# A change to a kernel

A Trainium2 kernel in raw Bass for eight cores. Each change is traced through the code before it is run; then its result is given, and at the end why.

## The inputs

From the reference program:

~~~python
kernel_name = 'mk_seq_preln_d1_jaxref_1024_773b11'
def setup_inputs(seed: int = 0):
    np.random.seed(seed)
    _w = jnp.asarray
    def _L0_attn_setup():
        import jax, jax.numpy as jnp
        import numpy as np
        key = jax.random.key(seed)
        ks = jax.random.split(key, 5)
        B, T, D = (4, 4096, 1024)
        x = jax.random.normal(ks[0], (B, T, D), dtype=jnp.float32)
        Wqkv = jax.random.normal(ks[1], (D, 3 * D), dtype=jnp.float32) * D ** (-0.5)
        bqkv = jax.random.normal(ks[2], (3 * D,), dtype=jnp.float32) * 0.02
        Wout = jax.random.normal(ks[3], (D, D), dtype=jnp.float32) * D ** (-0.5)
        bout = jax.random.normal(ks[4], (D,), dtype=jnp.float32) * 0.02
        return {'x': x, 'Wqkv': Wqkv, 'bqkv': bqkv, 'Wout': Wout, 'bout': bout}
    _L0_attn_in = _L0_attn_setup()
    def _L0_ffn_setup():
        import jax, jax.numpy as jnp
        import numpy as np
        LN_EPS = 1e-05
        def layer_norm(x, g, b):
            mu = jnp.mean(x, axis=-1, keepdims=True)
            var = jnp.mean(jnp.square(x - mu), axis=-1, keepdims=True)
            return (x - mu) * jax.lax.rsqrt(var + LN_EPS) * g + b
        def ternary_quant(w):
            scale = 1.0 / jnp.clip(jnp.mean(jnp.abs(w)), 1e-05)
            wq = jnp.clip(jnp.round(w * scale), -1.0, 1.0) / scale
            return w + jax.lax.stop_gradient(wq - w)
        key = jax.random.key(seed)
        ks = jax.random.split(key, 3)
        dim, hidden = (1024, 4096)
        B, S = (8, 1024)
        x = jax.random.normal(ks[0], (B, S, dim), dtype=jnp.float32)
        w1 = jax.random.normal(ks[1], (hidden, dim), dtype=jnp.float32) * 0.02
        w2 = jax.random.normal(ks[2], (dim, hidden), dtype=jnp.float32) * 0.02
        return {'x': x, 'ln1_g': jnp.ones((dim,), jnp.float32), 'ln1_b': jnp.zeros((dim,), jnp.float32), 'w1': w1, 'b1': jnp.zeros((hidden,), jnp.float32), 'ln2_g': jnp.ones((hidden,), jnp.float32), 'ln2_b': jnp.zeros((hidden,), jnp.float32), 'w2': w2, 'b2': jnp.zeros((dim,), jnp.float32)}
    _L0_ffn_in = _L0_ffn_setup()
    _d = {
        "L0_attn_x": _L0_attn_in["x"],
        "L0_attn_Wqkv": _L0_attn_in["Wqkv"],
        "L0_attn_bqkv": _L0_attn_in["bqkv"],
        "L0_attn_Wout": _L0_attn_in["Wout"],
        "L0_attn_bout": _L0_attn_in["bout"],
        "L0_ffn_ln1_g": _L0_ffn_in["ln1_g"],
        "L0_ffn_ln1_b": _L0_ffn_in["ln1_b"],
        "L0_ffn_w1": _L0_ffn_in["w1"],
        "L0_ffn_b1": _L0_ffn_in["b1"],
        "L0_ffn_ln2_g": _L0_ffn_in["ln2_g"],
        "L0_ffn_ln2_b": _L0_ffn_in["ln2_b"],
        "L0_ffn_w2": _L0_ffn_in["w2"],
        "L0_ffn_b2": _L0_ffn_in["b2"],
    }
    _x0 = _d["L0_attn_x"]
    _d["L0_attn_x"] = jax.random.normal(jax.random.fold_in(jax.random.key(seed), 1), (8, 4096, 1024), dtype=_x0.dtype)
    del _x0
    return _d
~~~

## The kernel

This version passes the check below. Parts that the changes do not touch are left out, as marked.

~~~python
import numpy as np
import ml_dtypes
from contextlib import ExitStack
from itertools import islice
import concourse.bass as bass
import concourse.mybir as mybir
from concourse.bass_utils import run_bass_kernel_spmd
F32 = mybir.dt.float32
BF16 = mybir.dt.bfloat16
FP8 = mybir.dt.float8e4
I8 = mybir.dt.int8
AF = mybir.ActivationFunctionType
ALU = mybir.AluOpType
AX = mybir.AxisListType
D = 1024
H = 4096
E3 = 3 * D
EPS = 1e-5
C_BQ = 0
C_G1 = 8
C_B1L = 16
C_B1F = 24
C_G2 = 56
C_B2L = 88
N_COLS = 120
NQ1 = 20
NK = 3
class Sem:
    def __init__(self, nc, es, name):
        self.h = es.enter_context(nc.semaphore(name))
        self.name = name
        self.n = 0
    def inc(self, inst, k=1):
        inst.then_inc(self.h, k)
        self.n += k
        return inst
def build_program(T):
    NT = T // 128
    NG = NT // 4
    nc = bass.Bass("TRN2", target_bir_lowering=False)
    x_d = nc.dram_tensor("x", [T, D], F32, kind="ExternalInput").ap()
    wqkv_d = nc.dram_tensor("wqkv", [D, E3], F32, kind="ExternalInput").ap()
    wout_d = nc.dram_tensor("wout", [D, D], F32, kind="ExternalInput").ap()
    w1t_d = nc.dram_tensor("w1t", [D, H], F32, kind="ExternalInput").ap()
    w2t_d = nc.dram_tensor("w2t", [H, D], F32, kind="ExternalInput").ap()
    cols_d = nc.dram_tensor("cols", [128, N_COLS], F32, kind="ExternalInput").ap()
    bkv_d = nc.dram_tensor("bkv", [1, 2 * D], F32, kind="ExternalInput").ap()
    bout_d = nc.dram_tensor("bout", [1, D], F32, kind="ExternalInput").ap()
    b2_d = nc.dram_tensor("b2", [1, D], F32, kind="ExternalInput").ap()
    out_d = nc.dram_tensor("out", [T, D], F32, kind="ExternalOutput").ap()
    x2_d = nc.dram_tensor("x2scr", [T, D], F32, kind="Internal").ap()
    zs_d = nc.dram_tensor("zscr", [4 * 128, 8 * 512], BF16, kind="Internal").ap()
# ... lines 53 to 58 left out
    def sb(name, shape, dtype):
        return es.enter_context(nc.sbuf_tensor(name, shape, dtype))
    with nc.sbuf_tensor("z1T", [128, 8 * T], BF16) as z1T:
        pass
    with nc.sbuf_tensor("hold_z", [128, 4 * T], F32) as hold_z:
# ... lines 64 to 72 left out
    onesf = sb("onesf", [128, 128], F32)
    cols = sb("cols_sb", [128, N_COLS], F32)
    gb4 = sb("gb4", [128, 128], BF16)
    cst = sb("cst", [128, 4], F32)
# ... lines 77 to 84 left out
    def sbA(name, shape, dtype):
        return esA.enter_context(nc.sbuf_tensor(name, shape, dtype))
# ... lines 87 to 90 left out
    with nc.sbuf_tensor("kb4", [128, 4 * D], F32) as kb4:
        pass
    wq = sbA("wq", [128, 8 * D], BF16)
    with nc.sbuf_tensor("hold_o", [128, 3 * D], F32) as hold_o:
# ... lines 95 to 98 left out
    with nc.sbuf_tensor("brow", [1, 2 * D], F32) as brow:
        pass
    wst = sbA("wst", [128, 4 * 1024], F32)
# ... lines 102 to 107 left out
    def sbB(name, shape, dtype):
        return esB.enter_context(nc.sbuf_tensor(name, shape, dtype))
# ... lines 110 to 123 left out
    def sbC(name, shape, dtype):
        return esC.enter_context(nc.sbuf_tensor(name, shape, dtype))
# ... lines 126 to 141 left out
    tps = p1.enter_context(nc.psum_tensor("tps", [128, D], BF16))
    mis = p1.enter_context(nc.psum_tensor("mis", [128, 512], F32))
    kvps = [p1.enter_context(nc.psum_tensor(f"kvps{i}", [128, D], F32)) for i in range(3)]
    p1.close()
    p2 = ExitStack()
    q0ps = p2.enter_context(nc.psum_tensor("q0ps", [128, 512], F32))
    p2.enter_context(nc.psum_tensor("pad_mis2", [128, 512], F32))
    q1ps = p2.enter_context(nc.psum_tensor("q1ps", [128, 512], F32))
    zps = p2.enter_context(nc.psum_tensor("zps", [128, 1024], BF16))
    patt = [p2.enter_context(nc.psum_tensor(f"patt{i}", [128, D], F32)) for i in range(2)]
# ... lines 152 to 154 left out
    y1p0 = p3.enter_context(nc.psum_tensor("y1p0", [128, 512], F32))
    p3.enter_context(nc.psum_tensor("pad_mis3", [128, 512], F32))
    y1p1 = p3.enter_context(nc.psum_tensor("y1p1", [128, 512], F32))
    y2x = p3.enter_context(nc.psum_tensor("y2x", [128, 512], F32))
    y2p = [p3.enter_context(nc.psum_tensor(f"y2p{i}", [128, D], F32)) for i in range(2)]
    p3.close()
    y1p = [y1p0, y1p1]
    def S(name):
        return Sem(nc, es, name)
    xl = [S(f"xl{i}") for i in range(4)]
    wl = [S(f"wl{i}") for i in range(4)]
# ... lines 166 to 169 left out
    kwl = [S(f"kwl{i}") for i in range(8)]
    vwl = [S(f"vwl{i}") for i in range(8)]
    wql = S("wql"); wol = [S(f"wol{i}") for i in range(2)]
    idl = S("idl"); coll = S("coll"); bkl = S("bkl"); bkm = S("bkm"); bkd = S("bkd"); boutl = S("boutl")
    b2l = S("b2l"); sell = S("sell")
    cini = S("cini"); gbd = S("gbd")
    bnd = S("bnd"); lsd = S("lsd"); h1d = S("h1d"); tpd = S("tpd"); hev = S("hev")
    kvm = S("kvm"); kve = S("kve"); knd = S("knd"); pd = S("pd"); acd = S("acd")
    wca = S("wca"); mrd = S("mrd"); mmm = S("mmm"); msc = S("msc"); q1d = S("q1d")
    kvf = S("kvf"); q0e = S("q0e"); wsd = S("wsd")
    qmm = S("qmm"); qrd = S("qrd"); nad = S("nad"); qnm = S("qnm"); qns = S("qns")
# ... lines 181 to 190 left out
             + [hold_z[:, (12 + q) * D:(13 + q) * D] for q in range(4)])
    NHELD = len(holds)
    held_at = {NQ1 - NHELD + q: holds[q] for q in range(NHELD)}
    held = list(held_at)
    rounds = held[7:9] + held[:4] + held[9:] + held[4:7]
    wseq = ([("m1", i) for i in range(32) if i not in held_at] + [("m1", i) for i in held]
            + [("m2", i) for i in range(12)])
    m2s = iter(range(12, 32))
    q1s = iter(range(NQ1 - NHELD))
    for k in range(NHELD):
        wseq += [("h1", rounds[k])] + [("m2", i) for i in islice(m2s, 2)]
        if k % 2 == 1:
            wseq.append(("q1", next(q1s)))
    wseq += [("m2", i) for i in m2s] + [("q1", i) for i in q1s]
    NW = len(wseq)
    wstep = [min(NK + i // 3, NT - 1) for i in range(NW)]
    of_step = [[i for i in range(NW) if wstep[i] == j] for j in range(NT)]
    wload = [i for i in range(NW) if wseq[i][0] != "h1"]
    load_of = {i: n for n, i in enumerate(wload)}
    ring_of = {}
    for i in wload:
        if not (wseq[i][0] == "m1" and wseq[i][1] in held_at):
            ring_of[i] = len(ring_of) % 4
    round_seq = [i for i, w in enumerate(wseq) if w[0] in ("q1", "h1")]
    round_no = {i: n for n, i in enumerate(round_seq)}
    round_pos = {w[1]: i for i, w in enumerate(wseq) if w[0] in ("q1", "h1")}
    m1_last = max(i for i, w in enumerate(wseq) if w[0] == "m1")
    m2_last = max(i for i, w in enumerate(wseq) if w[0] == "m2")
    STEP_M1 = wstep[m1_last] + 1
    STEP_M2 = wstep[m2_last] + 1
    assert sorted(round_pos) == list(range(NQ1)) and sum(w[0] == "m2" for w in wseq) == 32
    assert wstep[round_seq[0]] >= STEP_M1 + 3 and STEP_M2 + 1 < NT
    def held_done(*buffers):
        return max(round_pos[held[b]] for b in buffers) + 1
    N1H = 2 * (32 - NQ1)
    NH = N1H + 2 * 32
    halves = [list(range(3 * t, min(3 * t + 3, NH))) for t in range(NT)]
    assert 3 * (NT - 2) >= NH
    def w1_src(i):
        c, qd = i // 4, i % 4
        return w1t_d[c * 128:(c + 1) * 128, qd * 1024:(qd + 1) * 1024]
    def w2_src(r):
        return w2t_d[r * 128:(r + 1) * 128, :]
    def w1_dst(i):
        c, qd = i // 4, i % 4
        return w1q[:, c * H + qd * 1024:c * H + (qd + 1) * 1024]
    def wslot(s):
        return wst[:, s * 1024:(s + 1) * 1024]
    def w2slot(h):
        return wst2[:, (h % 3) * 512:(h % 3 + 1) * 512]
    def half_src(h):
        if h < N1H:
            i, hh = NQ1 + h // 2, h % 2
            return w1_src(i)[:, hh * 512:(hh + 1) * 512]
        r, hh = (h - N1H) // 2, h % 2
        return w2_src(r)[:, hh * 512:(hh + 1) * 512]
    def half_dst(h):
        if h < N1H:
            i, hh = NQ1 + h // 2, h % 2
            return w1_dst(i)[:, hh * 512:(hh + 1) * 512]
        k = h - N1H
        return w2blk(k // 2, k % 2)
    def xslot(n):
        return xr[:, (n % 4) * D:(n % 4 + 1) * D]
    def x2slot(t):
        return x2r[:, (t % 4) * D:(t % 4 + 1) * D]
    def rows(dram, t):
        return dram[t * 128:(t + 1) * 128, :]
    def qblock(s, e, i):
        r, k = (e // 2, i) if s % 2 == 0 else (i, e // 2)
        o = r * 1024 + (e % 2) * 512 + k * 128
        return qT[:, o:o + 128]
    def qchunk(s, e):
        q4 = qT[:, :].rearrange("p (r k) -> p r k", r=4)
        if s % 2 == 0:
            return q4[:, e // 2, (e % 2) * 512:(e % 2 + 1) * 512]
        o = (e % 2) * 512 + (e // 2) * 128
        return q4[:, :, o:o + 128]
    def qpsum(s, e):
        if s == 0 and 2 <= e < 6:
            return patt[(e - 2) // 2][:, (e % 2) * 512:(e % 2 + 1) * 512]
        return qps[e % 2][:, :]
# ... lines 273 to 275 left out
    def kbuf(j):
        return kb4[:, j * D:(j + 1) * D] if j < NK else kb[:, :]
    def vbuf(j):
        return kb4[:, 3 * D:4 * D] if j == 1 else vb[:, :]
    def zslot(g):
        return g if g < 4 else 2 + g % 2
    def zgroup(slot):
        return z1T[:, slot * 4096:(slot + 1) * 4096]
    def ztile(n):
        zg = zgroup(n // 4).rearrange("p (c t) -> p c t", c=8)
        return zg[:, :, (n % 4) * 128:(n % 4 + 1) * 128]
    def zblock(n, c):
        o = (n // 4) * 4096 + c * 512 + (n % 4) * 128
        return z1T[:, o:o + 128]
    def zmoving(slot, c):
        return z1T[:, slot * 4096 + c * 512:slot * 4096 + (c + 1) * 512]
    def w2blk(r, hh):
        o = hh * 16384 + r * 512
        return w2q[:, o:o + 512]
    def hq(j, i):
        return h4T[:, :].rearrange("p (r t) -> p r t", r=32)[
            :, 16 * j:16 * j + 16, 256 * i:256 * i + 256]
    def s3d(st):
        return st[:, :].rearrange("p (r t) -> p r t", r=16)
    def left(p, r, u):
        o = u * 128
        if p in (1, 2):
            o += ((p - 1) * 16 + r) * 512
            return h4T[:, o:o + 128]
        if p in (4, 7):
            o += 256 + ((16 if p == 4 else 0) + r) * 512
            return h4T[:, o:o + 128]
        st = {3: s4t, 5: s1t, 6: s2t}[p]
        return st[:, r * 256 + o:r * 256 + o + 128]
    def right(p, r):
        if p == 1:
            return w2blk(r, 0)
        if p == 2:
            return w2blk(16 + r, 0)
        if p == 3:
            return w2blk(16 + r, 1)
        tw = {4: t4w, 5: t1w, 6: t2w, 7: t3w}[p]
        return tw[:, r * 512:(r + 1) * 512]
    def pbank(p, u):
        if p in (1, 6, 7):
            return y2p[0][:, u * 512:(u + 1) * 512]
        if p in (2, 5, 3):
            return y2p[1][:, u * 512:(u + 1) * 512]
        return y1p1[:, :] if u else y2x[:, :]
    pseq = [(p, u) for p in (1, 2, 4, 6, 5, 7, 3) for u in range(2)]
    reads = {(1, 0): [(0, 0)], (1, 1): [(1, 0)], (2, 0): [(0, 0)], (2, 1): [(1, 0)],
# ... lines 327 to 329 left out
    def y2_done(g):
        return 0 if g < 0 else 4 + 14 * g
    def rd_of(g, p, u):
        return 14 * (g - 1) + pseq.index((p, u)) + 1
    def out_order(g):
        return [4 * g + i for i in ((0, 1, 2, 3) if g == 0 else (2, 3, 0, 1))]
    stores = [t for g in range(NG) for t in out_order(g)]
    with es, nc.Block() as block:
        @block.sync
        def _(sy):
            def load_x(n):
                xl[n % 4].inc(sy.dma_start(out=xslot(n), in_=rows(x_d, n % NT)), 16)
            def store_z(g):
                sy.wait_ge(zev.h, 4 * g + 4)
                zst[g - 4].inc(sy.dma_start(out=zs_d[(g - 4) * 128:(g - 3) * 128, :],
                                            in_=zgroup(g)), 16)
            load_x(0)
            load_x(1)
            load_x(2)
            sy.wait_ge(kwl[6].h, 16)
            load_x(3)
            for j in range(NT):
                sy.wait_ge(h1d.h, j + 1)
                if j < 4:
                    sy.wait_ge((vwl[1], vwl[3], vwl[5], vwl[7])[j].h, 16)
                load_x(j + 4)
            for t in range(NT - 4):
                sy.wait_ge(x2s[t % 4].h, 16 * (t // 4 + 1))
                sy.wait_ge(z1d.h, t + 1)
                load_x(NT + t + 4)
                if t % 4 == 1 and 4 <= t // 4 - 1 < 7:
                    store_z(t // 4 - 1)
            for k in range(4):
                sy.wait_ge(x2s[k].h, 16 * (NT // 4))
            sy.wait_ge(z1d.h, NT)
            for t in range(4):
                x2l[t].inc(sy.dma_start(out=x2slot(t), in_=rows(x2_d, t)), 16)
            sy.wait_ge(zpm.h, NT)
            sell.inc(sy.dma_start(out=selb[:, :], in_=sel_d.ap()), 16)
            b2l.inc(sy.dma_start(out=beta2b[:, :], in_=b2_d.broadcast_to([128, D])), 16)
            store_z(6)
            store_z(7)
            for k, t in enumerate(stores):
                sy.wait_ge(od.h, k + 1)
                ost[t % 4].inc(sy.dma_start(out=rows(out_d, t), in_=x2slot(t)), 16)
                if t + 4 < NT:
                    sy.wait_ge(ost[t % 4].h, 16 * (t // 4 + 1))
                    x2l[t % 4].inc(sy.dma_start(out=x2slot(t), in_=rows(x2_d, t + 4)), 16)
                g = k // 4
                if k % 4 == 3 and 1 <= g < 5:
                    sy.wait_ge(y1d.h, 32 * (g + 2))
                    sy.wait_ge(zst[g - 1].h, 16)
                    zld[g - 1].inc(sy.dma_start(out=zgroup(zslot(g + 3)),
                                                in_=zs_d[(g - 1) * 128:g * 128, :]), 16)
            for k in range(4):
                sy.wait_ge(ost[k].h, 16 * (NT // 4))
        @block.gpsimd
        def _(gp):
            for c in range(8):
                kwl[c].inc(gp.dma_start(out=wkv[:, c * 2 * D:c * 2 * D + D],
                                        in_=wqkv_d[c * 128:(c + 1) * 128, D:2 * D]), 16)
            for c in range(8):
                vwl[c].inc(gp.dma_start(out=wkv[:, c * 2 * D + D:(c + 1) * 2 * D],
                                        in_=wqkv_d[c * 128:(c + 1) * 128, 2 * D:3 * D]), 16)
            acd.inc(gp.memset(acc[:, :], 0.0))
            def accumulate(u):
                gp.wait_ge(pd.h, u + 1)
                gp.wait_ge(acd.h, u + 1)
                acd.inc(gp.tensor_tensor(out=acc[:, :], in0=acc[:, :], in1=vbuf(u),
                                         op=ALU.add))
            for j in range(NT):
                if j >= 1:
                    accumulate(j - 1)
                if j == 24:
                    gp.wait_ge(wca.h, held_done(0, 1, 2, 3))
                    for c in range(8):
                        wql.inc(gp.dma_start(out=wq[:, c * D:(c + 1) * D],
                                             in_=wqkv_d[c * 128:(c + 1) * 128, 0:D]), 16)
                if j == 30:
                    gp.wait_ge(wca.h, held_done(4, 5, 6))
                    for c in range(6):
                        wol[0].inc(gp.dma_start(out=wout[:, c * D:(c + 1) * D],
                                                in_=wout_d[c * 128:(c + 1) * 128, :]), 16)
            accumulate(NT - 1)
            gp.wait_ge(acd.h, NT + 1)
            for c in range(6, 8):
                wol[1].inc(gp.dma_start(out=wout[:, c * D:(c + 1) * D],
                                        in_=wout_d[c * 128:(c + 1) * 128, :]), 16)
            def xb(t):
                n = NT + t
                if t == 0:
                    gp.wait_ge(boutl.h, 16)
                gp.wait_ge(xl[n % 4].h, 16 * (n // 4 + 1))
                xbd.inc(gp.tensor_tensor(out=xslot(n), in0=xslot(n), in1=boutb[:, :],
                                         op=ALU.add))
            def norm_add(s, e):
                gp.wait_ge(qrd.h, 8 * s + e + 1)
                b = sq[:, (e % 2) * 512:(e % 2 + 1) * 512]
                if e == 0:
                    if s >= 1:
                        gp.wait_ge(qnm.h, s)
                    nad.inc(gp.tensor_copy(out=nacc[:, :], in_=b))
                else:
                    gp.wait_ge(nad.h, 8 * s + e)
                    nad.inc(gp.tensor_tensor(out=nacc[:, :], in0=nacc[:, :], in1=b,
                                             op=ALU.add))
            for e in range(4):
# ... lines 437 to 447 left out
            for g in range(NG):
                for m in range(32):
                    k = 32 * g + m
                    gp.wait_ge(sqd.h, k + 1)
                    a = accq[:, (g % 2) * 512:(g % 2 + 1) * 512]
                    b = sqb[:, (m % 2) * 512:(m % 2 + 1) * 512]
                    if m == 0:
                        if g >= 2:
                            gp.wait_ge(smm.h, g - 1)
                        aqd.inc(gp.tensor_copy(out=a, in_=b))
                    else:
                        gp.wait_ge(aqd.h, k)
                        aqd.inc(gp.tensor_tensor(out=a, in0=a, in1=b, op=ALU.add))
                if g == 0:
                    gp.wait_ge(cbd.h, 2)
                for t in range(4) if g == 0 else ():
                    gp.wait_ge(x2l[t % 4].h, 16 * (t // 4 + 1))
                    xb2.inc(gp.tensor_tensor(out=x2slot(t), in0=x2slot(t),
                                             in1=beta2b[:, :], op=ALU.add))
        @block.scalar
        def _(sc):
            idl.inc(sc.dma_start(out=identb[:, :], in_=ident_d.ap()), 16)
            bkl.inc(sc.dma_start(out=brow[:, :], in_=bkv_d), 16)
            coll.inc(sc.dma_start(out=cols[:, :], in_=cols_d), 16)
            def ln_std(n, tile_scale, tile_bias):
                st = stA[:, (n % 4) * 16:(n % 4 + 1) * 16]
                sc.wait_ge(bnd.h, n + 1)
                lsd.inc(sc.activation(out=st[:, 14:15], in_=st[:, 13:14], func=AF.Sqrt,
                                      scale=tile_scale, bias=tile_bias))
            def wplace(i):
                return wslot(ring_of[i]) if i in ring_of else held_at[wseq[i][1]]
            def load_w(n):
                i = wload[n]
                kind, ch = wseq[i]
                src = w2_src(ch) if kind == "m2" else w1_src(ch)
                if kind == "m1" and ch == held[0]:
                    sc.wait_ge(pd.h, NK)
                    sc.wait_ge(acd.h, 3)
                wl[n % 4].inc(sc.dma_start(out=wplace(i), in_=src), 16)
            def consume(i):
                kind, ch = wseq[i]
                if kind != "h1":
                    n = load_of[i]
                    sc.wait_ge(wl[n % 4].h, 16 * (n // 4 + 1))
                if kind in ("q1", "h1"):
                    r = round_no[i]
                    if r == 0:
                        sc.wait_ge(msc.h, 1)
                    if r >= 2:
                        sc.wait_ge(q1d.h, r - 1)
                    wca.inc(sc.activation(out=r8[:, (r % 2) * 1024:(r % 2 + 1) * 1024],
                                          in_=held_at[ch] if kind == "h1" else wplace(i),
                                          func=AF.Identity,
                                          scale=mc[:, 1:2], bias=cst[:, 2:3]))
                else:
                    col = ch if kind == "m1" else 32 + ch
                    junk = wplace(i)
                    if i not in ring_of:
                        junk = jk[:, :]
                        sc.drain()
                    wca.inc(sc.activation(out=junk, in_=wplace(i), func=AF.Abs,
                                          accum_out=wpart[:, col:col + 1]))
                    if i not in ring_of:
                        sc.drain()
                if kind != "h1" and n >= 1 and n + 3 < len(wload):
                    sc.wait_ge(wca.h, wload[n - 1] + 1)
                    load_w(n + 3)
            def h1_norm(n):
                st = stA[:, (n % 4) * 16:(n % 4 + 1) * 16]
                sc.wait_ge(rsd.h, n + 1)
                if n >= 2:
                    sc.wait_ge(tpd.h, n - 1)
                h1d.inc(sc.activation(out=h1[:, (n % 2) * D:(n % 2 + 1) * D], in_=xslot(n),
                                      func=AF.Identity, scale=st[:, 15:16],
                                      bias=st[:, 13:14]))
            def k_norm(j):
                ks = kst[:, (j % 4) * 3:(j % 4 + 1) * 3]
                sc.wait_ge(kve.h, kv_pos[j, 0] + 1)
                sc.activation(out=jk[:, :], in_=kbuf(j), func=AF.Square,
                              accum_out=ks[:, 0:1])
                sc.drain()
                knd.inc(sc.activation(out=ks[:, 1:2], in_=ks[:, 0:1], func=AF.Sqrt))
            def bias_evac(v):
                sc.wait_ge(bkm.h, 1)
                bkd.inc(sc.activation(out=bkvb[:, v * D:(v + 1) * D], in_=kvps[v + 1][:, :],
                                      func=AF.Identity, bias=cst[:, 2:3]))
            sc.wait_ge(cini.h, 1)
            for n in range(3):
                ln_std(n, 1.0, cst[:, 0:1])
                h1_norm(n)
                if n < 2:
                    bias_evac(n)
            for u in range(NK):
                k_norm(u)
            for n in range(3, 5):
                ln_std(n, 1.0, cst[:, 0:1])
                h1_norm(n)
            sc.wait_ge(vwl[6].h, 16)
            for n in range(4):
                load_w(n)
            ln_std(5, 1.0, cst[:, 0:1])
            h1_norm(5)
            for j in range(NK, NT):
                if j + 3 < NT:
                    ln_std(j + 3, 1.0, cst[:, 0:1])
                k_norm(j)
                if j + 3 < NT:
                    h1_norm(j + 3)
                for i in of_step[j]:
                    consume(i)
            def load_w2(h):
                w2l[h % 3].inc(sc.dma_start(out=w2slot(h), in_=half_src(h)), 16)
            def round2(h):
                sc.wait_ge(w2l[h % 3].h, 16 * (h // 3 + 1))
                if h == N1H:
                    sc.wait_ge(msc.h, 2)
                if h >= 2:
                    sc.wait_ge(q2d.h, h - 1)
                k = 1 if h < N1H else 3
                r2d.inc(sc.activation(out=r82[:, (h % 2) * 512:(h % 2 + 1) * 512],
                                      in_=w2slot(h), func=AF.Identity,
                                      scale=mc[:, k:k + 1], bias=cst[:, 2:3]))
                if h >= 1 and h + 2 < NH:
                    sc.wait_ge(r2d.h, h)
                    load_w2(h + 2)
            def q_chunk(s, e):
# ... lines 574 to 578 left out
                if s >= 1:
                    sc.wait_ge(atm.h, 4 * (s - 1) + e // 2 + 1)
                    sc.activation(out=qchunk(s, e), in_=src, func=AF.Identity,
                                  bias=cols[:, C_BQ + e:C_BQ + e + 1])
                else:
                    sc.wait_ge(q0e.h, e + 1)
                if s >= 1 or e >= 2:
# ... lines 586 to 589 left out
            def z1_norm(t):
                st = stA[:, (t % 4) * 16:(t % 4 + 1) * 16]
                sc.wait_ge(rsd.h, NT + t + 1)
                if t == 0:
                    sc.wait_ge(knd.h, NT)
                if t >= 2:
                    sc.wait_ge(zpm.h, t - 1)
                z1d.inc(sc.activation(out=z1[:, (t % 2) * D:(t % 2 + 1) * D],
                                      in_=xslot(NT + t), func=AF.Identity,
                                      scale=st[:, 15:16], bias=st[:, 13:14]))
            def store_x2(t):
                x2s[t % 4].inc(sc.dma_start(out=rows(x2_d, t), in_=xslot(NT + t)), 16)
            sc.wait_ge(wca.h, NW)
            sc.wait_ge(q1d.h, NQ1)
            boutl.inc(sc.dma_start(out=boutb[:, :], in_=bout_d.broadcast_to([128, D])), 16)
# ... lines 605 to 633 left out
            def square(k):
                m = k % 32
                sc.wait_ge(gld.h, k + 1)
                if k >= 2:
                    sc.wait_ge(aqd.h, k - 1)
                sqd.inc(sc.activation(out=sqb[:, (m % 2) * 512:(m % 2 + 1) * 512],
                                      in_=h4r[:, (m % 4) * 512:(m % 4 + 1) * 512],
                                      func=AF.Square))
            def gelu(k):
                m = k % 32
                sc.wait_ge(y1d.h, k + 1)
                if k >= 4:
                    sc.wait_ge(asd.h, k - 3)
                gld.inc(sc.activation(out=h4r[:, (m % 4) * 512:(m % 4 + 1) * 512],
                                      in_=y1p[m % 2][:, :], func=AF.Gelu,
                                      scale=mc[:, 0:1],
                                      bias=cols[:, C_B1F + m:C_B1F + m + 1]))
# ... lines 651 to 655 left out
            for g in range(NG):
# ... lines 657 to 666 left out
                if g + 1 < NG:
                    sc.drain()
                    sc.activation(out=kst[:, 0:1], in_=cst[:, 2:3], func=AF.Gelu,
                                  bias=cst[:, 2:3])
        @block.tensor
        def _(te):
            def transposes(j):
                te.wait_ge(h1d.h, j + 1)
                if j >= 1:
                    te.wait_ge(hev.h, j)
                hs = h1[:, (j % 2) * D:(j % 2 + 1) * D]
                for c in range(8):
                    mm = te.transpose(out=tps[:, c * 128:(c + 1) * 128],
                                      in_=hs[:, c * 128:(c + 1) * 128],
                                      identity=identb[:, :])
                tpd.inc(mm)
            def kv_part(j, v, c):
                ps = kvps[kv_pos[j, v] % 3]
                for hh in range(2):
                    w0 = c * 2 * D + v * D + hh * 512
                    mm = te.matmul(out=ps[:, hh * 512:(hh + 1) * 512],
                                   lhsT=zblock(j, c),
                                   rhs=wkv[:, w0:w0 + 512],
                                   start=(c == 0), stop=(c == 7))
                return mm
            def kv_mm(j, v):
                if v == 0:
                    te.wait_ge(hev.h, j + 1)
                te.wait_ge(kve.h, kv_pos[j, v] - 2)
                for c in range(8):
                    mm = kv_part(j, v, c)
                kvm.inc(mm)
            def scale_sums(w):
                te.wait_ge(mrd.h, w + 1)
                mmm.inc(te.matmul(out=mis[:, w:w + 1], lhsT=onesf[:, :], rhs=mc[:, 8 + w:9 + w],
                                  start=True, stop=True))
            te.wait_ge(bkl.h, 16)
            te.wait_ge(cini.h, 1)
            for k in range(4):
                mm = te.matmul(out=kvps[1 + k // 2][:, (k % 2) * 512:(k % 2 + 1) * 512],
                               lhsT=onesf[0:1, :], rhs=brow[0:1, k * 512:(k + 1) * 512],
                               start=True, stop=True)
            bkm.inc(mm)
            te.wait_ge(idl.h, 16)
            for u in range(NK):
                transposes(u)
                te.wait_ge(hev.h, u + 1)
                if u >= 1:
                    te.wait_ge(bkd.h, u)
                for c in range(2):
                    te.wait_ge(kwl[c].h, 16)
                    kv_part(u, 0, c)
            for c in range(2, 8):
                te.wait_ge(kwl[c].h, 16)
                for u in range(NK):
                    mm = kv_part(u, 0, c)
                    if c == 7:
                        kvm.inc(mm)
            for c in range(8):
                te.wait_ge(vwl[c].h, 16)
                for u in range(NK):
                    if c == 0:
                        te.wait_ge(kve.h, u + 1)
                    mm = kv_part(u, 1, c)
                    if c == 7:
                        kvm.inc(mm)
                if c in (3, 6):
                    transposes(NK + c // 6)
            for j in range(NK, NT):
                kv_mm(j, 0)
                if j + 2 < NT:
                    transposes(j + 2)
                if j == STEP_M1 + 1:
                    scale_sums(0)
                if j == STEP_M2 + 1:
                    scale_sums(1)
                kv_mm(j, 1)
            def q_mm(s, e):
                k = 8 * s + e
                if k == 0:
                    te.wait_ge(wql.h, 16 * 8)
                if k == 1:
                    te.wait_ge(kve.h, 2 * NT)
# ... lines 750 to 772 left out
            def z_transposes(t):
                te.wait_ge(z1d.h, t + 1)
                if t >= 1:
                    te.wait_ge(zev.h, t)
                zs = z1[:, (t % 2) * D:(t % 2 + 1) * D]
                for c in range(8):
                    mm = te.transpose(out=zps[:, c * 128:(c + 1) * 128],
                                      in_=zs[:, c * 128:(c + 1) * 128],
                                      identity=identb[:, :])
                zpm.inc(mm)
            def query_norms(s):
                te.wait_ge(nad.h, 8 * s + 8)
                for k in range(4):
                    mm = te.matmul(out=mis[:, 16 + k:17 + k],
                                   lhsT=nacc[:, k * 128:(k + 1) * 128],
                                   rhs=onesf[:, 0:1], start=True, stop=True)
                qnm.inc(mm)
# ... lines 790 to 853 left out
            def product(g, p, u):
                if p == 1:
                    if g == 1:
                        te.wait_ge(od.h, 4)
                    else:
                        te.wait_ge(y2r.h, rd_of(g - 1, 7, u))
                    te.wait_ge(h4d.h, 32 * g + 16)
                elif p == 2:
                    if g >= 2:
                        te.wait_ge(y2r.h, rd_of(g - 1, 3, u))
                    te.wait_ge(h4d.h, 32 * g + 32)
                elif p == 4 and u == 0:
                    te.wait_ge(asd.h, 32 * g + 32)
                elif p in (6, 7, 5, 3):
                    before = {6: 1, 7: 6, 5: 2, 3: 5}[p]
                    te.wait_ge(ssd.h, 4 * (g - 1) + {5: 1, 6: 2, 7: 3, 3: 4}[p])
                    te.wait_ge(y2r.h, rd_of(g, before, u))
                if g == 1 and p in (4, 6, 5, 7):
                    te.wait_ge(td.h, {5: 1, 7: 2, 6: 3, 4: 4}[p])
                for r in range(16):
                    mm = te.matmul(out=pbank(p, u), lhsT=left(p, r, u), rhs=right(p, r),
                                   start=(r == 0 and p in (1, 2, 4, 5)),
                                   stop=(r == 15), skip_group_check=True)
                y2d.inc(mm)
            def statistics(g):
                te.wait_ge(aqd.h, 32 * g + 32)
                te.wait_ge(asd.h, 32 * g + 32)
                for i in range(4):
                    te.matmul(out=mis[:, 24 + i:25 + i],
                              lhsT=accs[:, (g % 2) * 512 + i * 128:(g % 2) * 512 + (i + 1) * 128],
                              rhs=onesf[:, 0:1], start=True, stop=True)
                    mm = te.matmul(out=mis[:, 28 + i:29 + i],
                                   lhsT=accq[:, (g % 2) * 512 + i * 128:(g % 2) * 512 + (i + 1) * 128],
                                   rhs=onesf[:, 0:1], start=True, stop=True)
                smm.inc(mm)
# ... lines 889 to 929 left out
        def _(dv):
# ... lines 931 to 935 left out
            def stats(n):
                st = stA[:, (n % 4) * 16:(n % 4 + 1) * 16]
                xs = xslot(n)
                dv.bn_stats(out=st[:, 0:6], in_=xs[:, 0:512])
                dv.bn_stats(out=st[:, 6:12], in_=xs[:, 512:1024])
                dv.drain()
                bnd.inc(dv.bn_aggr(out=st[:, 12:14], in_=st[:, 0:12]))
            def rstd(n):
                st = stA[:, (n % 4) * 16:(n % 4 + 1) * 16]
                dv.wait_ge(lsd.h, n + 1)
                dv.reciprocal(out=st[:, 15:16], in_=st[:, 14:15])
                dv.drain()
                rsd.inc(dv.scalar_tensor_tensor(out=st[:, 13:14], in0=st[:, 12:13],
                                                scalar=-1.0, in1=st[:, 15:16],
                                                op0=ALU.mult, op1=ALU.mult))
            def stats_a1(n):
                dv.wait_ge(xl[n % 4].h, 16 * (n // 4 + 1))
                stats(n)
            def clip1(q):
                i = round_pos[q]
                r = round_no[i]
                dv.wait_ge(wca.h, i + 1)
                q1d.inc(dv.tensor_scalar(out=w1_dst(q),
                                         in0=r8[:, (r % 2) * 1024:(r % 2 + 1) * 1024],
                                         scalar1=1.0, scalar2=-1.0, op0=ALU.min,
                                         op1=ALU.max, saturate=False))
            def evac_t(n):
                dv.wait_ge(tpd.h, n + 1)
                if n == 24:
                    dv.wait_ge(wca.h, held_done(7, 8))
                if n == 28:
                    dv.wait_ge(wca.h, held_done(9, 10))
                hev.inc(dv.tensor_copy(out=ztile(n),
                                       in_=tps[:, :].rearrange("p (c t) -> p c t", c=8)))
            def evac_k(j):
                idx = kv_pos[j, 0]
                dv.wait_ge(kvm.h, idx + 1)
                if j == 0:
                    dv.wait_ge(bkd.h, 1)
                if j > NK:
                    dv.wait_ge(knd.h, j)
                    dv.wait_ge(pd.h, j)
                kve.inc(dv.tensor_tensor(out=kbuf(j), in0=kvps[idx % 3][:, :],
                                         in1=bkvb[:, 0:D], op=ALU.add))
            def evac_v(j):
                idx = kv_pos[j, 1]
                dv.wait_ge(kvm.h, idx + 1)
                if j == 0:
                    dv.wait_ge(bkd.h, 2)
                if j >= 2:
                    dv.wait_ge(acd.h, (j if j == 2 else j + 1))
                kve.inc(dv.tensor_tensor(out=vbuf(j), in0=kvps[idx % 3][:, :],
                                         in1=bkvb[:, D:2 * D], op=ALU.add))
            def product(j):
                ks = kst[:, (j % 4) * 3:(j % 4 + 1) * 3]
                dv.wait_ge(knd.h, j + 1)
                dv.reciprocal(out=ks[:, 2:3], in_=ks[:, 1:2])
                dv.drain()
                pd.inc(dv.scalar_tensor_tensor(out=vbuf(j), in0=kbuf(j),
                                               scalar=ks[:, 2:3], in1=vbuf(j),
                                               op0=ALU.mult, op1=ALU.mult))
            def means(j):
                for w, at, last in ((0, STEP_M1, m1_last), (1, STEP_M2, m2_last)):
                    if j == at:
                        dv.wait_ge(wca.h, last + 1)
                        mrd.inc(dv.reduce_sum(out=mc[:, 8 + w:9 + w],
                                              in_=wpart[:, 32 * w:32 * w + 32], axis=AX.X))
                    if j == at + 2 or (j == NT and at + 2 == NT):
                        dv.wait_ge(mmm.h, w + 1)
                        dv.tensor_scalar(out=mc[:, 2 * w:2 * w + 1], in0=mis[:, w:w + 1],
                                         scalar1=1.0 / (H * D), scalar2=EPS,
                                         op0=ALU.mult, op1=ALU.max)
                        dv.drain()
                        msc.inc(dv.reciprocal(out=mc[:, 2 * w + 1:2 * w + 2],
                                              in_=mc[:, 2 * w:2 * w + 1]))
                        dv.drain()
            for n in range(3):
                stats_a1(n)
                rstd(n)
                evac_t(n)
            for u in range(NK):
                evac_k(u)
            for n in range(3, 5):
                stats_a1(n)
                rstd(n)
                evac_t(n)
            evac_v(0)
            product(0)
            evac_v(1)
            product(1)
            stats_a1(5)
            evac_v(2)
            product(2)
            rstd(5)
            for j in range(NK, NT):
                if j > NK:
                    evac_v(j - 1)
                    product(j - 1)
                if j + 3 < NT:
                    stats_a1(j + 3)
                evac_k(j)
                if j + 3 < NT:
                    rstd(j + 3)
                if j + 2 < NT:
                    evac_t(j + 2)
                for i in of_step[j - 1]:
                    if i in round_no:
                        clip1(wseq[i][1])
                means(j)
                if j == 4:
# ... lines 1046 to 1055 left out
            product(NT - 1)
            for i in of_step[NT - 1]:
                if i in round_no:
                    clip1(wseq[i][1])
            means(NT)
            def clip2(h):
                dv.wait_ge(r2d.h, h + 1)
                if h == N1H:
                    dv.wait_ge(kvm.h, 2 * NT)
                q2d.inc(dv.tensor_scalar(out=half_dst(h),
                                         in0=r82[:, (h % 2) * 512:(h % 2 + 1) * 512],
                                         scalar1=1.0, scalar2=-1.0, op0=ALU.min,
                                         op1=ALU.max, saturate=False))
            def z_evac(t):
                dv.wait_ge(zpm.h, t + 1)
                for c in range(8):
                    last = dv.tensor_scalar(
                        out=zblock(t, c),
                        in0=zps[:, c * 128:(c + 1) * 128],
                        scalar1=cols[:, C_G1 + c:C_G1 + c + 1],
                        scalar2=cols[:, C_B1L + c:C_B1L + c + 1],
                        op0=ALU.mult, op1=ALU.add)
                zev.inc(last)
            def residual(s, i):
                t = 4 * s + i
                dv.wait_ge(atm.h, t + 1)
                dv.wait_ge(xbd.h, t + 1)
                x2d.inc(dv.scalar_tensor_tensor(
                    out=xslot(NT + t), in0=patt[t % 2][:, :],
                    scalar=qst[:, (s % 2) * 8 + 4 + i:(s % 2) * 8 + 5 + i],
                    in1=xslot(NT + t), op0=ALU.mult, op1=ALU.add))
                dv.drain()
            def weight_sum(p, q):
                f = slice(q * 2048, (q + 1) * 2048)
                b12, b21, b22 = (w2q[:, a:a + 8192] for a in (16384, 8192, 24576))
                out, in0, in1 = {5: (t1w, b12, w2q[:, 0:8192]), 7: (t3w, b22, b12),
                                 6: (t2w, b22, t1w), 4: (t4w, b21, t2w)}[p]
                last = dv.tensor_tensor(out=out[:, f], in0=in0[:, f], in1=in1[:, f],
                                        saturate=False, op=ALU.subtract)
                if q == 3:
                    td.inc(last)
                    dv.drain()
            def q0_evac(e):
                dv.wait_ge(qmm.h, e + 1)
                q0e.inc(dv.tensor_scalar(out=qchunk(0, e), in0=qpsum(0, e),
                                         scalar1=cols[:, C_BQ + e:C_BQ + e + 1],
                                         scalar2=None, op0=ALU.add))
            def scale_wout(c):
                if c == 0:
                    dv.wait_ge(wol[0].h, 16 * 6)
                if c == 6:
                    dv.wait_ge(wol[1].h, 16 * 2)
                w = wout[:, c * D:(c + 1) * D]
                wsd.inc(dv.tensor_scalar(out=w, in0=w, scalar1=kvc[:, c:c + 1],
                                         scalar2=None, op0=ALU.mult))
# ... lines 1111 to 1179 left out
            def tail(g, i):
                t = 4 * g + i
                sv = sB[:, (g % 2) * 32:(g % 2 + 1) * 32]
                xs = x2slot(t)
                dv.wait_ge(xb2.h, t + 1)
                dv.scalar_tensor_tensor(out=xs, in0=cs2b[:, :], scalar=sv[:, 28 + i:29 + i],
                                        in1=xs, op0=ALU.mult, op1=ALU.add)
                dv.wait_ge(y2d.h, t + 1)
                dv.drain()
                od.inc(dv.scalar_tensor_tensor(out=xs, in0=y2p[t % 2][:, :],
                                               scalar=sv[:, 24 + i:25 + i], in1=xs,
                                               op0=ALU.mult, op1=ALU.add))
# ... lines 1192 to 1204 left out
            def factors(g):
                sv = sB[:, (g % 2) * 32:(g % 2 + 1) * 32]
                dv.wait_ge(sd2.h, g + 1)
                dv.reciprocal(out=sv[:, 20:24], in_=sv[:, 16:20])
                dv.drain()
                dv.tensor_scalar(out=sv[:, 24:28], in0=sv[:, 20:24], scalar1=mc[:, 2:3],
                                 scalar2=None, op0=ALU.mult)
                dv.scalar_tensor_tensor(out=sv[:, 28:32], in0=sv[:, 0:4], scalar=-1.0,
                                        in1=sv[:, 20:24], op0=ALU.mult, op1=ALU.mult)
                dv.drain()
            def constants(g, i):
                t = 4 * g + i
                xs = x2slot(t)
                dv.scalar_tensor_tensor(out=xs, in0=cs2b[:, :],
                                        scalar=sB[:, (g % 2) * 32 + 28 + i:(g % 2) * 32 + 29 + i],
                                        in1=xs, op0=ALU.mult, op1=ALU.add)
                dv.drain()
                dv.tensor_tensor(out=xs, in0=xs, in1=beta2b[:, :], op=ALU.add)
                dv.drain()
# ... lines 1224 to 1301 left out
    def f32(name):
        return np.asarray(inputs[name], dtype=np.float32)
    def col(v):
        return v.reshape(-1, 128).T
# ... lines 1306 to 1326 left out
def kernel(**inputs):
    per_core = _shard_inputs(inputs)
    T = per_core[0]["x"].shape[0]
    nc = build_program(T)
    res = run_bass_kernel_spmd(nc, per_core, core_ids=list(range(len(per_core))))
    return np.stack([r["out"] for r in res.results], axis=0)
~~~

## The check

Each version is built for the chip and then run in the instruction-level simulator with its race detector on. The run must end, and the outputs must be finite and agree with the reference within bounds. A version can fail by a data race, a semaphore race, a deadlock, NaN or inf, wrong values, a read of memory that it has not written, or a refusal by the build. The simulator fills memory that was never written with NaN and refuses most reads of bytes that still belong to an earlier tile.

## Change 1, to the kernel above

~~~diff
--- before.py
+++ after.py
@@ -25,6 +25,7 @@
 N_COLS = 120
 NQ1 = 20
 NK = 3
+NFIRST = 5
 class Sem:
     def __init__(self, nc, es, name):
         self.h = es.enter_context(nc.semaphore(name))
@@ -203,7 +204,7 @@
             wseq.append(("q1", next(q1s)))
     wseq += [("m2", i) for i in m2s] + [("q1", i) for i in q1s]
     NW = len(wseq)
-    wstep = [min(NK + i // 3, NT - 1) for i in range(NW)]
+    wstep = [NK - 1 if i < NFIRST else min(NK + (i - NFIRST) // 3, NT - 1) for i in range(NW)]
     of_step = [[i for i in range(NW) if wstep[i] == j] for j in range(NT)]
     wload = [i for i in range(NW) if wseq[i][0] != "h1"]
     load_of = {i: n for n, i in enumerate(wload)}
@@ -353,6 +354,11 @@
                 if j < 4:
                     sy.wait_ge((vwl[1], vwl[3], vwl[5], vwl[7])[j].h, 16)
                 load_x(j + 4)
+                if j == 2:
+                    sy.wait_ge(bkm.h, 2)
+                    sy.wait_ge(vwl[6].h, 16)
+                    for n in range(4):
+                        wl[n].inc(sy.dma_start(out=wslot(n), in_=w1_src(wseq[n][1])), 16)
             for t in range(NT - 4):
                 sy.wait_ge(x2s[t % 4].h, 16 * (t // 4 + 1))
                 sy.wait_ge(z1d.h, t + 1)
@@ -400,12 +406,12 @@
             for j in range(NT):
                 if j >= 1:
                     accumulate(j - 1)
-                if j == 24:
-                    gp.wait_ge(wca.h, held_done(0, 1, 2, 3))
-                    for c in range(8):
+                if 22 <= j < 26:
+                    gp.wait_ge(wca.h, held_done(j - 22))
+                    for c in (2 * (j - 22), 2 * (j - 22) + 1):
                         wql.inc(gp.dma_start(out=wq[:, c * D:(c + 1) * D],
                                              in_=wqkv_d[c * 128:(c + 1) * 128, 0:D]), 16)
-                if j == 30:
+                if j == 29:
                     gp.wait_ge(wca.h, held_done(4, 5, 6))
                     for c in range(6):
                         wol[0].inc(gp.dma_start(out=wout[:, c * D:(c + 1) * D],
@@ -528,25 +534,22 @@
                 sc.drain()
                 knd.inc(sc.activation(out=ks[:, 1:2], in_=ks[:, 0:1], func=AF.Sqrt))
             def bias_evac(v):
-                sc.wait_ge(bkm.h, 1)
+                sc.wait_ge(bkm.h, v + 1)
                 bkd.inc(sc.activation(out=bkvb[:, v * D:(v + 1) * D], in_=kvps[v + 1][:, :],
                                       func=AF.Identity, bias=cst[:, 2:3]))
             sc.wait_ge(cini.h, 1)
             for n in range(3):
                 ln_std(n, 1.0, cst[:, 0:1])
                 h1_norm(n)
-                if n < 2:
-                    bias_evac(n)
+                if n >= 1:
+                    bias_evac(n - 1)
             for u in range(NK):
                 k_norm(u)
-            for n in range(3, 5):
+            for n in range(3, 6):
                 ln_std(n, 1.0, cst[:, 0:1])
                 h1_norm(n)
-            sc.wait_ge(vwl[6].h, 16)
-            for n in range(4):
-                load_w(n)
-            ln_std(5, 1.0, cst[:, 0:1])
-            h1_norm(5)
+            for i in of_step[NK - 1]:
+                consume(i)
             for j in range(NK, NT):
                 if j + 3 < NT:
                     ln_std(j + 3, 1.0, cst[:, 0:1])
@@ -702,14 +705,19 @@
                                   start=True, stop=True))
             te.wait_ge(bkl.h, 16)
             te.wait_ge(cini.h, 1)
-            for k in range(4):
-                mm = te.matmul(out=kvps[1 + k // 2][:, (k % 2) * 512:(k % 2 + 1) * 512],
-                               lhsT=onesf[0:1, :], rhs=brow[0:1, k * 512:(k + 1) * 512],
-                               start=True, stop=True)
-            bkm.inc(mm)
+            def bias_rows(v):
+                for k in range(2):
+                    o = v * D + k * 512
+                    mm = te.matmul(out=kvps[1 + v][:, k * 512:(k + 1) * 512],
+                                   lhsT=onesf[0:1, :], rhs=brow[0:1, o:o + 512],
+                                   start=True, stop=True)
+                bkm.inc(mm)
+            bias_rows(0)
             te.wait_ge(idl.h, 16)
             for u in range(NK):
                 transposes(u)
+                if u == 0:
+                    bias_rows(1)
                 te.wait_ge(hev.h, u + 1)
                 if u >= 1:
                     te.wait_ge(bkd.h, u)
@@ -730,8 +738,8 @@
                     mm = kv_part(u, 1, c)
                     if c == 7:
                         kvm.inc(mm)
-                if c in (3, 6):
-                    transposes(NK + c // 6)
+                if c in (4, 7):
+                    transposes(NK + c // 7)
             for j in range(NK, NT):
                 kv_mm(j, 0)
                 if j + 2 < NT:
@@ -1012,21 +1020,23 @@
             for n in range(3):
                 stats_a1(n)
                 rstd(n)
-                evac_t(n)
+                if n >= 1:
+                    evac_t(n - 1)
+            evac_t(2)
             for u in range(NK):
                 evac_k(u)
-            for n in range(3, 5):
+            for n in range(3, 6):
                 stats_a1(n)
                 rstd(n)
-                evac_t(n)
+                if n == 4:
+                    evac_t(3)
             evac_v(0)
             product(0)
+            evac_t(4)
             evac_v(1)
             product(1)
-            stats_a1(5)
             evac_v(2)
             product(2)
-            rstd(5)
             for j in range(NK, NT):
                 if j > NK:
                     evac_v(j - 1)
~~~

### Trace

1. The hunks in order.
   - `NFIRST = 5` is added.
   - `wstep` puts i = 0..4 in step 2, and the rest in `3 + (i-5)//3`.
   - sync, after `load_x(6)`: waits `bkm` 2 and `vwl[6]`, then makes four loads into `wst` slots 0..3 on `wl[0..3]`.
   - gpsimd: `wq` loads go two chunks at a time at j = 22..25; the first `wout` load moves from j = 30 to 29.
   - scalar: `bias_evac(v)` waits `bkm` v+1 and runs one n later; the first `load_w` calls and their `vwl[6]` wait are removed; norms 3..5 are followed by `consume` of step 2.
   - tensor: `bias_rows` is split, each half incrementing `bkm`; transposes 3 and 4 move to c = 4 and 7.
   - vector: the early `evac_t` calls move later; `stats_a1(5)` and `rstd(5)` move earlier.

2. The schedule with numbers. `held_done(7, 8)` guards `hold_z` blocks 12 and 13, so the printed indices give 11 held buffers: 0..3, 4..6 and 7..10. Then `wseq` has 21 + 11 + 12 = 44 entries. Eleven rounds follow with 20 m2 and five q1, then four q1: NW = 84. The h1 positions are 44, 47, 51, 54, 58, 61, 65, 68, 72, 75, 79; q1 are 50, 57, 64, 71, 78, 80..83. `m1_last` = 31 gives step 11 and `STEP_M1` = 12. `m2_last` = 77 gives step 27 and `STEP_M2` = 28. The assert needs `wstep[44]` = 16 >= 15, and 29 < 32. Both hold.

3. Are the means ready for the rounds? Vector at j = 12 waits `wca` 32, which scalar reaches in step 11. Tensor at j = 13 does `scale_sums(0)`; vector at j = 14 sets `msc` 1; scalar needs it at step 16. For w = 1 the steps are 28, 29 and 30, all inside the loop, so the `j == NT` branch is not needed.

4. Can the compressed rounds deadlock? `consume` of round r waits `q1d` r-1, and vector clips step j-1 at j. Step 18 holds i = 50 (r = 2) and 51 (r = 3); r = 3 needs round 1 (i = 47, step 17), clipped at vector j = 18. Before that clip vector needs `lsd` 22 and `h1d` 21, both issued by scalar before its step-18 `consume`. The tightest step is 28, with i = 80, 81, 82 as rounds 16..18. Round 18 needs round 16, clipped at vector j = 29. There `j + 3 < NT` is false, so no `rstd` waits on scalar step 29; `evac_t(31)` needs `h1_norm(31)`, which scalar issues in step 28 ahead of `consume`; `product(28)` needs `knd` 29, also earlier. No cycle. The last, i = 83, is step 29, clipped at j = 30.

5. Do the sync loads hit live bytes? `brow` is allocated and released just before `wst`, so its 8 KiB share slots 0 and 1. The readers are the `bias_rows` matmuls, and `bkm` 2 comes from the last of the second pair. Tensor waited `bkl` before reading, so the `brow` load is also past. `sy.wait_ge(bkm.h, 2)` closes both. Sources are `wseq[0..3]`, m1 0..3, none held (held are 9..19), and `ring_of` gives slots 0..3, as `wplace` reads.

6. Two queues now increment `wl`. Is there a semaphore race? The Trainium skill's DMA page warns that two DMAs in flight on one semaphore can fill each other's count. Load 4 raises `wl[0]` again, but it is issued in `consume(1)`, after scalar passed `wl[0]` >= 16 in `consume(0)` and `wca` >= 1. Load 5 follows `consume(1)` in the same way, and so on. Only one transfer per semaphore is ever outstanding, and the slot's in-place `Abs` has completed.

7. Removing scalar's `vwl[6]` wait: sync now holds that wait, and the scalar-side loads follow `wl` completions. Held load 21 keeps `pd` >= 3 and `acd` >= 3.

8. The prologue, engine by engine. Tensor: `bias_rows(0)`, transposes(0) (`h1d` 1), `bias_rows(1)`, then `hev` 1. Scalar: norms 0 and 1, `bias_evac(0)` (`bkm` 1), `ln_std(2)`, `h1_norm(2)` (`tpd` 1), `bias_evac(1)` (`bkm` 2). Vector: stats and `rstd` 0 and 1, `evac_t(0)`, stats and `rstd` 2, `evac_t(1)`, `evac_t(2)`. `rstd(2)` needs `lsd` 3, which follows only `bias_evac(0)`. transposes(2) needs `h1d` 3 and `hev` 2; neither waits on `evac_t(2)`. It runs through.

9. PSUM in that window. Each `kvps` is 4 KiB, two whole banks. `bias_evac(0)` reads `kvps[1]` while tensor may write `kvps[2]`: different banks. Accumulation for u = 1 waits `bkd` 1, and u = 2 waits `bkd` 2; this takes `kv_pos` as 0..2 for the first K tiles, its definition being left out. `tps` is rewritten only after `hev` j.

10. The second part. Vector does stats and `rstd` 3 and 4, `evac_t(3)`, stats and `rstd` 5. transposes(3) at c = 4 needs `hev` 3 and `h1d` 4; scalar reaches `h1_norm(3)` after the K norms, whose `kve` values precede. `h1_norm(5)` needs `tpd` 4, from c = 4. Then `evac_v(0)` waits `kvm` for c = 7, which tensor issues before transposes(4). That needs `hev` 4 (done) and `h1d` 5; `evac_t(4)` follows `product(0)`. In the loop, transposes(5) needs `hev` 5 and `h1d` 6. Could sync stall `load_x(7)`? Its new waits depend on tensor's early work and unconditional gpsimd loads, so no.

11. `stA` reuse by the earlier `stats_a1(5)`: slot 1 was last read by `h1_norm(1)`, and `load_x(5)` waits `h1d` 2, so `xl` carries the order. Drains inside `stats` and `rstd` are kept.

12. The finer `wq` loads. Chunk pair 2b, 2b+1 is 4 KiB, exactly one D-wide fp32 block b of `kb4`. `held_done(0..3)` = 52, 55, 59, 62, reached in scalar steps 18..21, before gpsimd j = 22..25 can matter for progress. `wql` still totals 128. `wout` at j = 29 waits 80, scalar step 27; the accumulates through 28 are already issued. Which buffer is `holds[0..6]` is partly left out; the old guards and sizes agree with this mapping.

13. Weighing: no fault was found. The riskiest new access is sync's write of `wst` over `brow`, closed by `sy.wait_ge(bkm.h, 2)`; next is round 18 in step 28, closed by the absence of `rstd` at j = 29. The omitted alias lines leave a little doubt. The forecast is a pass.

Verdict before the run: it passes the check (chance of passing: 87 in 100).

### Result

The version passed the check. It also gave the right result on a Trainium2 chip.

## Why change 1 passed

A near version failed with a data race:

~~~text
RaceCondition: Single-core race (core 0)
WRITE(wst) without proper synchronization with prior op READ(brow) which is PE instruction #11, but this WRITE is only synchronized with PE instructions through #10. The current op is SDMA packets on HWDGE queue of SP (qSPDynamicHW) engines 0,1,2,3,4,5,6,7,8,9,10,11,12,13,14,15 (#8 on engine 0).
Prior Instruction I-4702 :  PE Matmult out=[dt.float32@kvps2_set:[[1024, 128], [1, 512]]] in=[dt.float32@brow_set+1024:[[2048, 1], [1, 512]], dt.float32@onesf_set:[[128, 1], [1, 128]]] start_tensor_calc=True stop_tensor_calc=True tile_size=(32, 128) tile_position=(0, 0) 
[cut]
~~~

From that version to this one:

~~~diff
--- before.py
+++ after.py
@@ -356,4 +356,5 @@
                 load_x(j + 4)
                 if j == 2:
+                    sy.wait_ge(bkm.h, 2)
                     sy.wait_ge(vwl[6].h, 16)
                     for n in range(4):
~~~

The four `wst` loads moved from scalar to sync. `brow` is allocated and released just before `wst`, so its 8 KiB lie under slots 0 and 1, and the loads may start only after the last `bias_rows` matmul has read `brow`.

In the kernel before change 1 scalar issued these loads after `bias_evac`, which waited `bkm` 1, raised after all four matmuls. Sync has no such history. At j == 2 it holds `h1d` 3; `h1_norm(2)` waited `tpd` 1, so tensor is known only through `transposes(0)`. That is two matmuls of `bias_rows(0)` plus eight transposes: ten instructions. The `vwl[6]` wait covers a gpsimd load that waits for nothing on tensor.

The near version lacked `sy.wait_ge(bkm.h, 2)`, and its message says exactly this: synchronized "through #10", while #11 reads `brow_set+1024` into `kvps2_set`, the first matmul of `bias_rows(1)`. Those bytes lie in slot 1. With the line, `bkm` 2 is raised by the last matmul of the second pair, so every `brow` read is complete before the first load.

The rule comes from the message and code: a write to shared bytes must be ordered after the last read. The Trainium skill's PSUM page adds that an increment attached to the matmul fires on completion.

The trace in hindsight. Step 5 decided it: it found `brow` under slots 0 and 1 and closed the write with `bkm` 2, the line the near version lacked. The recount gives 44 entries before the rounds, NW = 84, `STEP_M1` 12, `STEP_M2` 28, `wca` guards 52, 55, 59, 62 and 80, and rounds 16 to 18 in step 28, as written. Step 2 inferred the 11 held buffers, step 9 took `kv_pos` as 0..2 and step 12 the `holds` mapping, all of them set in left-out lines; the run found no race or wrong value there.

To carry over. When DMA loads move to another engine's queue, list the waits the old queue had already passed, and check that the new queue is ordered after the last reader of any buffer sharing the destination bytes, not merely after an earlier instruction of that reader's engine.
